# Reworked start-up of the conditional residual kernel: zero-padded first factor matmul, chunk 0 weights in two halves, reordered initial loads, single-copy factor stacks for early batches

A Trainium2 kernel in raw Bass, reviewed for correctness before it was run.

## The reference

~~~python
import numpy as np
import jax
import jax.numpy as jnp
def _softmax(x, axis=-1):
    return jax.nn.softmax(x, axis=axis)
def _gelu(x):
    return jax.nn.gelu(x, approximate=True)
def _silu(x):
    return jax.nn.silu(x)
def _sigmoid(x):
    return jax.nn.sigmoid(x)
def _layernorm(x, axis=-1, eps=1e-05):
    m = jnp.mean(x, axis=axis, keepdims=True)
    v = jnp.var(x, axis=axis, keepdims=True)
    return (x - m) / jnp.sqrt(v + eps)
def _scatter_add(tgt, idx, src, axis=0):
    return tgt.at[idx].add(src)
def _segment_sum(src, seg, n):
    return jax.ops.segment_sum(src, seg, n)
kernel_name = 'mk_cond_resid_d1_seqx_r2_cf21ce'
def setup_inputs(seed: int=0):
    np.random.seed(seed)
    _w = jnp.asarray
    def _rec_inputs():
        import jax
        import jax.numpy as jnp
        _rk = jax.random.key(seed)
        x = -0.0003929 + 0.9999 * jax.random.normal(jax.random.fold_in(_rk, 1), (32, 512, 512), jnp.float32)
        _lenS = 512 - jax.random.randint(jax.random.fold_in(_rk, 7), (32,), 0, max(1, 512 // 4) + 1, jnp.int32)
        _lenS2 = 512 - jax.random.randint(jax.random.fold_in(_rk, 8), (32,), 0, max(1, 512 // 4) + 1, jnp.int32)
        fside_Bx1x1024x16_0 = 0.00222621 + 0.99962 * jax.random.normal(jax.random.fold_in(_rk, 11), (32, 1, 512, 16), jnp.float32)
        cond_1024 = -0.00745576 + 0.997402 * jax.random.normal(jax.random.fold_in(_rk, 12), (32, 512), jnp.float32)
        return (x, fside_Bx1x1024x16_0, cond_1024)
    x, fside_Bx1x1024x16_0, cond_1024 = _rec_inputs()
    def _L0_cond_setup():
        import jax, jax.numpy as jnp
        import numpy as np
        B, F_, IN, OUT, R = (32, 256, 512, 512, 16)
        key = jax.random.key(seed)
        ks = jax.random.split(key, 6)
        x = jax.random.normal(ks[0], (B, F_, IN), dtype=jnp.float32)
        u = jax.random.normal(ks[1], (B, 1, OUT, R), dtype=jnp.float32)
        v = jax.random.normal(ks[2], (B, 1, IN, R), dtype=jnp.float32)
        b = jax.random.normal(ks[3], (B, 1, OUT), dtype=jnp.float32)
        lim = 1.0 / np.sqrt(IN)
        W = jax.random.uniform(ks[4], (OUT, IN), minval=-lim, maxval=lim, dtype=jnp.float32)
        fc_bias = jax.random.uniform(ks[5], (OUT,), minval=-lim, maxval=lim, dtype=jnp.float32)
        return {'x': x, 'u': u, 'v': v, 'b': b, 'W': W, 'fc_bias': fc_bias}
    _L0_cond_all = _L0_cond_setup()
    _L0_cond_in = {k: v for k, v in _L0_cond_all.items() if k in ('W', 'fc_bias')}
    del _L0_cond_all
    return {'x': x, 'fside_Bx1x1024x16_0': fside_Bx1x1024x16_0, 'cond_1024': cond_1024, 'L0_cond_W': _L0_cond_in['W'], 'L0_cond_fc_bias': _L0_cond_in['fc_bias']}
def reference(x, fside_Bx1x1024x16_0, cond_1024, L0_cond_W, L0_cond_fc_bias):
    import jax
    import jax.numpy as jnp
    def _L0_cond_ref(x, u, v, b, W, fc_bias):
        import jax, jax.numpy as jnp
        import numpy as np
        B, F_, IN, OUT, R = (32, 256, 512, 512, 16)
        inch = x.shape[-1]
        r = v.shape[-1]
        z1 = jnp.einsum('bfi,bir->bfr', x, v[:, 0]) / inch
        z = jnp.einsum('bfr,bor->bfo', z1, u[:, 0]) / r
        y = jnp.einsum('bfi,oi->bfo', x, W) + fc_bias + z + b
        return jax.nn.gelu(y, approximate=False)
    x = x + _L0_cond_ref(x, fside_Bx1x1024x16_0, fside_Bx1x1024x16_0, cond_1024[:, None, :], L0_cond_W, L0_cond_fc_bias)
    return x
_drawn_inputs = setup_inputs
def setup_inputs(seed=0):
    import zlib
    import numpy as np
    out = dict(_drawn_inputs(seed))
    spreads = {}
    factors = {'fside_Bx1x1024x16_0': 8.0, 'L0_cond_fc_bias': 3.98}
    for name, (base, spread) in spreads.items():
        noise = np.random.default_rng([zlib.crc32(name.encode()), seed]).standard_normal(out[name].shape)
        drawn = base * np.exp(spread * noise) if base else spread * noise
        out[name] = jnp.asarray(drawn.astype(out[name].dtype))
    for name, factor in factors.items():
        out[name] = (out[name] * factor).astype(out[name].dtype)
    return out
~~~

## The kernel before

This version passed the check below.

~~~python
from contextlib import ExitStack
import concourse.bass as bass
from concourse import mybir
P = 128
UNROLL = 4
def cond_residual_kernel(nc, x_t, w_t, factors, cond, fc_bias, out_t):
    fp32 = mybir.dt.float32
    fp32r = mybir.dt.float32r
    ALU = mybir.AluOpType
    ACT = mybir.ActivationFunctionType
    BATCHES, FEATURES, ROWS = x_t.shape
    CHUNKS = FEATURES // P
    GROUPS = BATCHES // UNROLL
    RANK = factors.shape[0] // UNROLL
    UPDATE_SCALE = 1.0 / (FEATURES * RANK)
    X_SLOTS = UNROLL
    SLOTS = 2
    TILES = 2
    TILE = P // TILES
    STACK_DMAS = 5 * TILES
    HALF = CHUNKS // 2
    PIECEWISE = 2
    WARM_UPS = 5
    PHASES = ((0, 1), (2, 3), (1, 0), (3, 2))
    ctx = ExitStack()
    with ctx:
        def sb(name, shape, dt):
            return ctx.enter_context(nc.sbuf_tensor(name, shape, dt))
        def ps(name, shape, dt):
            return ctx.enter_context(nc.psum_tensor(name, shape, dt))
        def sem(name):
            return ctx.enter_context(nc.semaphore(name))
        base_w = sb("base_w", [P, CHUNKS, FEATURES], fp32)
        full_w = sb("full_w", [P, CHUNKS, FEATURES], fp32)
        w_high = [sb(f"w_high{s}", [P, CHUNKS, FEATURES], fp32r) for s in range(SLOTS)]
        w_low = [sb(f"w_low{s}", [P, CHUNKS, FEATURES], fp32r) for s in range(SLOTS)]
        x_in = [sb(f"x_in{s}", [P, CHUNKS, ROWS], fp32) for s in range(X_SLOTS)]
        x_high = [sb(f"x_high{s}", [P, CHUNKS, ROWS], fp32r) for s in range(SLOTS)]
        x_low = [sb(f"x_low{s}", [P, CHUNKS, ROWS], fp32r) for s in range(SLOTS)]
        result = [sb(f"result{s}", [P, CHUNKS, ROWS], fp32) for s in range(SLOTS)]
        f_first = sb("f_first", [RANK, FEATURES], fp32)
        f_parts = sb("f_parts", [UNROLL * RANK, GROUPS, 3, FEATURES], fp32)
        f_stack = [sb(f"f_stack{s}", [P, 2, FEATURES], fp32r) for s in range(SLOTS)]
        cond_sb = sb("cond_sb", [P, BATCHES, CHUNKS], fp32)
        fc_sb = sb("fc_sb", [P, CHUNKS], fp32)
        bias = sb("bias", [P, BATCHES * CHUNKS], fp32)
        idle = sb("idle", [P, ROWS], mybir.dt.bfloat16)
        idle_gelu = sb("idle_gelu", [P, 1], fp32)
        update = ps("update", [P, CHUNKS, FEATURES], fp32)
        y = [ps(f"y{m}", [P, ROWS], fp32) for m in range(CHUNKS)]
        f_first_loaded = sem("f_first_loaded")
        f_loaded = [sem("f_loaded_group0"), sem("f_loaded_rest")]
        bias_loaded = sem("bias_loaded")
        w_loaded = [sem(f"w_loaded{c}") for c in range(CHUNKS)]
        x_first_loaded = [sem(f"x_first_loaded{c}") for c in range(CHUNKS)]
        x_loaded = [sem(f"x_loaded{s}") for s in range(X_SLOTS)]
        f_high_ready = sem("f_high_ready")
        f_low_ready = sem("f_low_ready")
        stacked = [sem(f"stacked{s}") for s in range(SLOTS)]
        bias_ready = sem("bias_ready")
        idle_zeroed = sem("idle_zeroed")
        update_ready = sem("update_ready")
        full_w_ready = sem("full_w_ready")
        w_high_ready = sem("w_high_ready")
        w_low_ready = sem("w_low_ready")
        x_high_ready = sem("x_high_ready")
        x_low_ready = sem("x_low_ready")
        half_summed = sem("half_summed")
        y_ready = sem("y_ready")
        gelu_ready = sem("gelu_ready")
        result_ready = sem("result_ready")
        stored = [sem(f"stored{s}") for s in range(SLOTS)]
        def made(b):
            if isinstance(b, int) and b < PIECEWISE:
                return CHUNKS * (b + 1)
            return CHUNKS * PIECEWISE + b - (PIECEWISE - 1)
        def piecewise(t, j):
            return isinstance(t, int) and UNROLL * t + j < PIECEWISE
        def batch_chunks(dram, b, chunks):
            return dram[bass.ds(b, 1)].rearrange("a (p c) f -> p (a c) f", c=CHUNKS)[:, chunks, :]
        def groups(engine, step):
            for j in range(UNROLL):
                step(0, j)
            with engine.Fori(1, GROUPS - 1) as t:
                for j in range(UNROLL):
                    step(t, j)
            for j in range(UNROLL):
                step(GROUPS - 1, j)
        def is_first(t, j):
            return isinstance(t, int) and t == 0 and j == 0
        def is_last(t, j):
            return isinstance(t, int) and t == GROUPS - 1 and j == UNROLL - 1
        def is_whole(t, j):
            return piecewise(t, j) or is_last(t, j)
        def half_rows(half):
            return slice(half * TILE, (half + 1) * TILE)
        def next_batch(t, j):
            return t + (j + 1) // UNROLL, (j + 1) % UNROLL
        def previous_batch(t, j):
            return (t, j - 1) if j else (t - 1, UNROLL - 1)
        block = ctx.enter_context(nc.Block())
        @block.sync
        def _(sp):
            def load_x(t, j):
                sp.dma_start(x_in[j][:, :, :],
                             batch_chunks(x_t, UNROLL * t + j, slice(0, CHUNKS))).then_inc(x_loaded[j], 16)
            def stack_factors(t, j):
                parts = f_parts[j * RANK:(j + 1) * RANK, bass.ds(t, 1), :, :].rearrange("r a h i -> r (a h) i")
                slot = j % SLOTS
                high, low = parts[:, 0:1, :], parts[:, 1:2, :]
                for copy in range(TILES):
                    row = copy * TILE
                    for g, sides, pair in ((0, slice(0, 2), high.to_broadcast([RANK, 2, FEATURES])),
                                           (1, slice(0, 2), parts[:, 0:2, :]),
                                           (2, slice(0, 1), low), (2, slice(1, 2), high),
                                           (3, slice(0, 2), low.to_broadcast([RANK, 2, FEATURES]))):
                        sp.dma_start(f_stack[slot][row + g * RANK:row + (g + 1) * RANK, sides, :].bitcast(fp32),
                                     pair).then_inc(stacked[slot], 16)
            sp.dma_start(f_first[:, :], factors[0:RANK, 0, :]).then_inc(f_first_loaded, 16)
            for c in range(CHUNKS):
                sp.dma_start(base_w[:, c, :], w_t[:, c, :]).then_inc(w_loaded[c], 16)
            load_x(0, 1)
            sp.dma_start(cond_sb[:, :, :], cond).then_inc(bias_loaded, 16)
            sp.dma_start(fc_sb[:, :], fc_bias).then_inc(bias_loaded, 16)
            sp.wait_ge(f_low_ready, 1)
            stack_factors(0, 1)
            stack_factors(0, 2)
            sp.dma_start(f_parts[:, 1:GROUPS, 2, :], factors[:, 1:GROUPS, :]).then_inc(f_loaded[1], 16)
            for j in range(2, X_SLOTS):
                load_x(0, j)
            def step(t, j):
                b = UNROLL * t + j
                last_group = isinstance(t, int) and t == GROUPS - 1
                if not (last_group and j >= UNROLL - 3):
                    t3, j3 = t + (j + 3) // UNROLL, (j + 3) % UNROLL
                    sp.wait_ge(update_ready, made(b + 1))
                    stack_factors(t3, j3)
                parts = [slice(0, HALF), slice(HALF, CHUNKS)]
                if is_last(t, j):
                    parts[1:] = [slice(m, m + 1) for m in range(HALF, CHUNKS)]
                for n, part in enumerate(parts):
                    sp.wait_ge(result_ready, 2 * b + n + 1)
                    sp.dma_start(batch_chunks(out_t, b, part),
                                 result[j % SLOTS][:, part, :]).then_inc(stored[j % SLOTS], 16)
                if j == 0 and not last_group:
                    sp.wait_ge(f_low_ready, t + 2)
                if not last_group:
                    load_x(t + 1, j)
            groups(sp, step)
            sp.wait_ge(stored[0], 2 * 16 * BATCHES // SLOTS)
            sp.wait_ge(stored[1], 2 * 16 * BATCHES // SLOTS + 16 * (HALF - 1))
        @block.scalar
        def _(act):
            def split_factors(t):
                act.wait_ge(f_loaded[0 if isinstance(t, int) and t == 0 else 1], 16)
                nc.scalar.activation(f_parts[:, bass.ds(t, 1), 0, :].bitcast(fp32r),
                                     f_parts[:, bass.ds(t, 1), 2, :], ACT.Copy).then_inc(f_high_ready, 1)
            def split_x(t, j):
                act.wait_ge(x_loaded[j], 16 * (t + 1) if j else 16 * t)
                b = UNROLL * t + j
                if not (isinstance(t, int) and b < SLOTS):
                    act.wait_ge(y_ready, CHUNKS * (b - 1))
                nc.scalar.activation(x_high[j % SLOTS][:, :, :], x_in[j][:, :, :],
                                     ACT.Copy).then_inc(x_high_ready, 1)
            def split_w(t, j):
                act.wait_ge(full_w_ready, made(UNROLL * t + j))
                nc.scalar.activation(w_high[j % SLOTS][:, :, :], full_w[:, :, :],
                                     ACT.Copy).then_inc(w_high_ready, 1)
            def high_pieces(b, c):
                if b == 0:
                    act.wait_ge(x_first_loaded[c], 16)
                else:
                    act.wait_ge(x_loaded[b], 16)
                nc.scalar.activation(x_high[b][:, c, :], x_in[b][:, c, :], ACT.Copy).then_inc(x_high_ready, 1)
                act.wait_ge(full_w_ready, CHUNKS * b + c + 1)
                nc.scalar.activation(w_high[b][:, c, :], full_w[:, c, :], ACT.Copy).then_inc(w_high_ready, 1)
            def gelu(t, j, m):
                b = UNROLL * t + j
                act.wait_ge(y_ready, CHUNKS * b + (m if is_whole(t, j) else m // TILES * TILES + 1) + 1)
                if m == 0 and not (isinstance(t, int) and b < SLOTS):
                    act.wait_ge(stored[j % SLOTS], 2 * 16 * (UNROLL // SLOTS * t + j // SLOTS))
                if m == 0 and is_first(t, j):
                    act.wait_ge(bias_ready, 1)
                nc.scalar.activation(result[j % SLOTS][:, m, :], y[m][:, :], ACT.Gelu,
                                     bias=bias[:, bass.ds(b * CHUNKS + m, 1)]).then_inc(gelu_ready, 1)
            for c in range(CHUNKS):
                act.dma_start(x_in[0][:, c, :],
                              x_t[0].rearrange("(p c) f -> p c f", c=CHUNKS)[:, c, :]).then_inc(x_first_loaded[c], 16)
                if c == 0:
                    act.dma_start(f_parts[:, 0, 2, :], factors[:, 0, :]).then_inc(f_loaded[0], 16)
            act.wait_ge(idle_zeroed, 1)
            nc.scalar.activation(idle_gelu[:, :], idle[:, 0:1], ACT.Gelu)
            for c in range(CHUNKS):
                high_pieces(0, c)
                if c == 0:
                    split_factors(0)
            def step(t, j):
                b = UNROLL * t + j
                last_group = isinstance(t, int) and t == GROUPS - 1
                tn, jn = next_batch(t, j)
                tp, jp = previous_batch(t, j)
                if not is_first(t, j) and not is_whole(tp, jp):
                    for m in range(TILES, CHUNKS):
                        gelu(tp, jp, m)
                if piecewise(tn, jn):
                    for c in range(CHUNKS // 2):
                        high_pieces(b + 1, c)
                elif not is_last(t, j):
                    split_x(tn, jn)
                    split_w(tn, jn)
                for m in range(CHUNKS if is_whole(t, j) else TILES):
                    gelu(t, j, m)
                if piecewise(tn, jn):
                    for c in range(CHUNKS // 2, CHUNKS):
                        high_pieces(b + 1, c)
                if j == 0 and not last_group:
                    split_factors(t + 1)
            groups(act, step)
        @block.vector
        def _(dve):
            def low_part(out, whole, high, ready):
                nc.vector.tensor_tensor(out, whole, high.bitcast(fp32), ALU.subtract).then_inc(ready, 1)
            def full_weights(chunks):
                nc.vector.scalar_tensor_tensor(full_w[:, chunks, :], update[:, chunks, :], UPDATE_SCALE,
                                               base_w[:, chunks, :], ALU.mult, ALU.add).then_inc(full_w_ready, 1)
            def low_factors(t):
                dve.wait_ge(f_high_ready, t + 1)
                low_part(f_parts[:, bass.ds(t, 1), 1, :].bitcast(fp32r), f_parts[:, bass.ds(t, 1), 2, :],
                         f_parts[:, bass.ds(t, 1), 0, :], f_low_ready)
            def pieces(b, c):
                n, one = CHUNKS * b + c + 1, slice(c, c + 1)
                dve.wait_ge(update_ready, n)
                if b == 0:
                    dve.wait_ge(w_loaded[c], 16)
                else:
                    dve.wait_ge(w_high_ready, n - CHUNKS)
                    dve.wait_ge(w_low_ready, n - CHUNKS)
                full_weights(one)
                dve.wait_ge(x_high_ready, n)
                low_part(x_low[b][:, one, :], x_in[b][:, one, :], x_high[b][:, one, :], x_low_ready)
                dve.wait_ge(w_high_ready, n)
                low_part(w_low[b][:, one, :], full_w[:, one, :], w_high[b][:, one, :], w_low_ready)
            for c in range(CHUNKS):
                pieces(0, c)
                if c == 0:
                    low_factors(0)
            dve.wait_ge(bias_loaded, 2 * 16)
            nc.vector.tensor_tensor(bias[:, :].rearrange("p (b m) -> p b m", m=CHUNKS), cond_sb[:, :, :],
                                    fc_sb[:, :].rearrange("p (a m) -> p a m", a=1)
                                    .to_broadcast([P, BATCHES, CHUNKS]), ALU.add).then_inc(bias_ready, 1)
            def add_x(t, j, chunks):
                dve.wait_ge(gelu_ready, CHUNKS * (UNROLL * t + j) + chunks.stop)
                part = result[j % SLOTS][:, chunks, :]
                nc.vector.tensor_tensor(part, part, x_in[j][:, chunks, :], ALU.add).then_inc(result_ready, 1)
            def finish_previous(t, j):
                if not is_first(t, j):
                    add_x(*previous_batch(t, j), slice(HALF, CHUNKS))
                if j == 1 and not (isinstance(t, int) and t == GROUPS - 1):
                    low_factors(t + 1)
            def step(t, j):
                b = UNROLL * t + j
                tn, jn = next_batch(t, j)
                slot = jn % SLOTS
                if piecewise(tn, jn):
                    for c in range(CHUNKS):
                        pieces(b + 1, c)
                elif not is_last(t, j):
                    dve.wait_ge(update_ready, made(b + 1))
                    dve.wait_ge(w_high_ready, made(b))
                    dve.wait_ge(w_low_ready, made(b))
                    full_weights(slice(0, CHUNKS))
                if not piecewise(t, j):
                    finish_previous(t, j)
                if not is_last(t, j) and not piecewise(tn, jn):
                    dve.wait_ge(x_high_ready, made(b + 1))
                    low_part(x_low[slot][:, :, :], x_in[jn][:, :, :], x_high[slot][:, :, :], x_low_ready)
                    dve.wait_ge(w_high_ready, made(b + 1))
                    low_part(w_low[slot][:, :, :], full_w[:, :, :], w_high[slot][:, :, :], w_low_ready)
                if piecewise(t, j):
                    finish_previous(t, j)
                add_x(t, j, slice(0, HALF))
            groups(dve, step)
            for m in range(HALF, CHUNKS):
                add_x(GROUPS - 1, UNROLL - 1, slice(m, m + 1))
        @block.gpsimd
        def _(pool):
            nc.gpsimd.memset(idle[:, :], 0.0).then_inc(idle_zeroed, 1)
        @block.tensor
        def _(pe):
            def high_high(slot, m, c):
                nc.tensor.matmul(y[m][:, :], w_high[slot][:, c, m * P:(m + 1) * P], x_high[slot][:, c, :],
                                 start=(c == 0), stop=False)
            def high_low(slot, m, c):
                nc.tensor.matmul(y[m][:, :], w_high[slot][:, c, m * P:(m + 1) * P], x_low[slot][:, c, :],
                                 start=False, stop=False)
            def low_high(slot, m, c):
                mm = nc.tensor.matmul(y[m][:, :], w_low[slot][:, c, m * P:(m + 1) * P], x_high[slot][:, c, :],
                                      start=False, stop=(c == CHUNKS - 1))
                if c == CHUNKS - 1:
                    mm.then_inc(y_ready, 1)
            def half_product(w, x, half, m, c, first, last):
                rows = half_rows(half)
                return nc.tensor.matmul(y[m][:, :], w[rows, c, m * P:(m + 1) * P], x[rows, c, :],
                                        start=first, stop=last)
            def halves(b, slot, phase):
                tiles = PHASES[phase]
                opens = phase < CHUNKS // TILES
                if opens:
                    pe.wait_ge(gelu_ready, CHUNKS * (b - 1) + max(tiles) + 1)
                else:
                    pe.wait_ge(half_summed, CHUNKS * (b - PIECEWISE) + max(tiles) + 1)
                for c in range(CHUNKS):
                    for half, m in enumerate(tiles):
                        half_product(w_high[slot], x_high[slot], half, m, c, opens and c == 0, False)
                    for half, m in enumerate(tiles):
                        half_product(w_high[slot], x_low[slot], half, m, c, False, False)
                if phase == 0:
                    pe.wait_ge(w_low_ready, made(b))
                for c in range(CHUNKS):
                    for half, m in enumerate(tiles):
                        mm = half_product(w_low[slot], x_high[slot], half, m, c, False,
                                          not opens and c == CHUNKS - 1)
                        if c == CHUNKS - 1:
                            mm.then_inc(half_summed if opens else y_ready, 1)
            def piece(b, c):
                n = CHUNKS * b + c + 1
                if c == CHUNKS - 1:
                    pe.wait_ge(x_low_ready, n)
                    pe.wait_ge(w_low_ready, n)
                    for m in range(CHUNKS):
                        high_high(b, m, c)
                        high_low(b, m, c)
                        low_high(b, m, c)
                    return
                pe.wait_ge(x_high_ready, n)
                pe.wait_ge(w_high_ready, n)
                for m in range(CHUNKS):
                    if b > 0 and c == 0:
                        pe.wait_ge(gelu_ready, CHUNKS * (b - 1) + m + 1)
                    high_high(b, m, c)
                pe.wait_ge(x_low_ready, n)
                for m in range(CHUNKS):
                    high_low(b, m, c)
                pe.wait_ge(w_low_ready, n)
                for m in range(CHUNKS):
                    low_high(b, m, c)
            def first_update(c):
                nc.tensor.matmul(update[:, c, :], f_first[:, c * P:(c + 1) * P], f_first[:, :],
                                 start=True, stop=True).then_inc(update_ready, 1)
            def rank_update(t, j):
                slot = j % SLOTS
                b = UNROLL * t + j
                uses = UNROLL // SLOTS * t + (j // SLOTS + 1 if slot else j // SLOTS)
                pe.wait_ge(stacked[slot], 16 * STACK_DMAS * uses)
                pe.wait_ge(full_w_ready, made(b - 1))
                for c in range(CHUNKS):
                    rows = half_rows(c % TILES)
                    mm = nc.tensor.matmul(update[:, c, :], f_stack[slot][rows, 0, c * P:(c + 1) * P],
                                          f_stack[slot][rows, 1, :], start=True, stop=True)
                    if piecewise(t, j) or c == CHUNKS - 1:
                        mm.then_inc(update_ready, 1)
            pe.wait_ge(idle_zeroed, 1)
            for _ in range(WARM_UPS):
                nc.tensor.matmul(y[0][:, :], idle[:, 0:P], idle[:, :], start=True, stop=True)
            pe.wait_ge(f_first_loaded, 16)
            for c in range(CHUNKS - 1):
                first_update(c)
            for c in range(CHUNKS):
                if c == 1:
                    first_update(CHUNKS - 1)
                if c == CHUNKS // 2:
                    rank_update(0, 1)
                piece(0, c)
            def step(t, j):
                b = UNROLL * t + j
                slot = j % SLOTS
                if is_first(t, j):
                    return
                if piecewise(t, j):
                    for c in range(CHUNKS):
                        if c == CHUNKS // 2:
                            rank_update(*next_batch(t, j))
                        piece(b, c)
                    return
                if not is_last(t, j):
                    rank_update(*next_batch(t, j))
                pe.wait_ge(w_high_ready, made(b))
                pe.wait_ge(x_low_ready, made(b))
                if not is_last(t, j):
                    for phase in range(CHUNKS):
                        halves(b, slot, phase)
                    return
                for m in range(CHUNKS):
                    pe.wait_ge(gelu_ready, CHUNKS * (b - 1) + m + 1)
                    for c in range(CHUNKS):
                        high_high(slot, m, c)
                        high_low(slot, m, c)
                    if m == 0:
                        pe.wait_ge(w_low_ready, made(b))
                    for c in range(CHUNKS):
                        low_high(slot, m, c)
            groups(pe, step)
def kernel(x, fside_Bx1x1024x16_0, cond_1024, L0_cond_W, L0_cond_fc_bias):
    import numpy as np
    import concourse.bacc as bacc
    from concourse import mybir as _mybir
    from concourse.bass_utils import run_bass_kernel_spmd
    x = np.asarray(x)
    batches, rows, features = x.shape
    chunks = features // P
    rank = fside_Bx1x1024x16_0.shape[-1]
    x_t = np.ascontiguousarray(x.transpose(0, 2, 1))
    w_t = np.ascontiguousarray(np.asarray(L0_cond_W).reshape(P, chunks, P, chunks).transpose(2, 3, 1, 0)
                               .reshape(P, chunks, features))
    factors = np.asarray(fside_Bx1x1024x16_0).reshape(batches // UNROLL, UNROLL, P, chunks, rank)
    factors = np.ascontiguousarray(factors.transpose(1, 4, 0, 3, 2).reshape(UNROLL * rank, batches // UNROLL, features))
    cond = np.ascontiguousarray(np.asarray(cond_1024).reshape(batches, P, chunks).transpose(1, 0, 2))
    fc_bias = np.ascontiguousarray(np.asarray(L0_cond_fc_bias).reshape(P, chunks))
    nc = bacc.Bacc("TRN2", target_bir_lowering=False, num_devices=1)
    arrays = {"x_t": x_t, "w_t": w_t, "factors": factors, "cond": cond, "fc_bias": fc_bias}
    args = [nc.dram_tensor(name, a.shape, _mybir.dt.from_np(a.dtype), kind="ExternalInput").ap()
            for name, a in arrays.items()]
    out_t = nc.dram_tensor("out_t", x_t.shape, _mybir.dt.float32, kind="ExternalOutput").ap()
    cond_residual_kernel(nc, *args, out_t)
    got = run_bass_kernel_spmd(nc, [arrays], core_ids=[0])
    return np.ascontiguousarray(got.results[0]["out_t"].transpose(0, 2, 1))
~~~

## The change

The change shortens the time until the first useful matmul. The first rank update contracts over all 128 partitions of a zero-padded `f_first`. Chunk 0 of the weights flows through PE, Vector and Scalar in two 256-column halves, so work on the first half can start while the second is still being produced. Early batches stack their factors once instead of twice, loads are reordered over the two DMA queues, and `w_t` is laid out chunk-major so that each weight chunk is contiguous in DRAM.

~~~diff
--- before.py
+++ after.py
@@ -16,12 +16,13 @@
     X_SLOTS = UNROLL
     SLOTS = 2
     TILES = 2
     TILE = P // TILES
-    STACK_DMAS = 5 * TILES
+    PART_DMAS = 5
     HALF = CHUNKS // 2
     PIECEWISE = 2
-    WARM_UPS = 5
+    WARM_UPS = 2
+    EDGE = FEATURES // 2
     PHASES = ((0, 1), (2, 3), (1, 0), (3, 2))
     ctx = ExitStack()
     with ctx:
         def sb(name, shape, dt):
@@ -37,9 +38,9 @@
         x_in = [sb(f"x_in{s}", [P, CHUNKS, ROWS], fp32) for s in range(X_SLOTS)]
         x_high = [sb(f"x_high{s}", [P, CHUNKS, ROWS], fp32r) for s in range(SLOTS)]
         x_low = [sb(f"x_low{s}", [P, CHUNKS, ROWS], fp32r) for s in range(SLOTS)]
         result = [sb(f"result{s}", [P, CHUNKS, ROWS], fp32) for s in range(SLOTS)]
-        f_first = sb("f_first", [RANK, FEATURES], fp32)
+        f_first = sb("f_first", [P, FEATURES], fp32)
         f_parts = sb("f_parts", [UNROLL * RANK, GROUPS, 3, FEATURES], fp32)
         f_stack = [sb(f"f_stack{s}", [P, 2, FEATURES], fp32r) for s in range(SLOTS)]
         cond_sb = sb("cond_sb", [P, BATCHES, CHUNKS], fp32)
         fc_sb = sb("fc_sb", [P, CHUNKS], fp32)
@@ -48,8 +49,13 @@
         idle_gelu = sb("idle_gelu", [P, 1], fp32)
         update = ps("update", [P, CHUNKS, FEATURES], fp32)
         y = [ps(f"y{m}", [P, ROWS], fp32) for m in range(CHUNKS)]
         f_first_loaded = sem("f_first_loaded")
+        f_first_zeroed = sem("f_first_zeroed")
+        edge_w_loaded = sem("edge_w_loaded")
+        edge_updated = sem("edge_updated")
+        edge_full_w_ready = sem("edge_full_w_ready")
+        edge_w_high_ready = sem("edge_w_high_ready")
         f_loaded = [sem("f_loaded_group0"), sem("f_loaded_rest")]
         bias_loaded = sem("bias_loaded")
         w_loaded = [sem(f"w_loaded{c}") for c in range(CHUNKS)]
         x_first_loaded = [sem(f"x_first_loaded{c}") for c in range(CHUNKS)]
@@ -97,38 +103,43 @@
         def next_batch(t, j):
             return t + (j + 1) // UNROLL, (j + 1) % UNROLL
         def previous_batch(t, j):
             return (t, j - 1) if j else (t - 1, UNROLL - 1)
+        def in_whole(t, j):
+            return isinstance(t, int) and UNROLL * t + j <= PIECEWISE
+        def load_x(engine, t, j):
+            engine.dma_start(x_in[j][:, :, :],
+                             batch_chunks(x_t, UNROLL * t + j, slice(0, CHUNKS))).then_inc(x_loaded[j], 16)
         block = ctx.enter_context(nc.Block())
         @block.sync
         def _(sp):
-            def load_x(t, j):
-                sp.dma_start(x_in[j][:, :, :],
-                             batch_chunks(x_t, UNROLL * t + j, slice(0, CHUNKS))).then_inc(x_loaded[j], 16)
             def stack_factors(t, j):
                 parts = f_parts[j * RANK:(j + 1) * RANK, bass.ds(t, 1), :, :].rearrange("r a h i -> r (a h) i")
                 slot = j % SLOTS
                 high, low = parts[:, 0:1, :], parts[:, 1:2, :]
-                for copy in range(TILES):
+                for copy in range(1 if in_whole(t, j) else TILES):
                     row = copy * TILE
                     for g, sides, pair in ((0, slice(0, 2), high.to_broadcast([RANK, 2, FEATURES])),
                                            (1, slice(0, 2), parts[:, 0:2, :]),
                                            (2, slice(0, 1), low), (2, slice(1, 2), high),
                                            (3, slice(0, 2), low.to_broadcast([RANK, 2, FEATURES]))):
                         sp.dma_start(f_stack[slot][row + g * RANK:row + (g + 1) * RANK, sides, :].bitcast(fp32),
                                      pair).then_inc(stacked[slot], 16)
-            sp.dma_start(f_first[:, :], factors[0:RANK, 0, :]).then_inc(f_first_loaded, 16)
-            for c in range(CHUNKS):
-                sp.dma_start(base_w[:, c, :], w_t[:, c, :]).then_inc(w_loaded[c], 16)
-            load_x(0, 1)
+            sp.dma_start(f_first[P - RANK:P, :], factors[0:RANK, 0, :]).then_inc(f_first_loaded, 16)
+            sp.dma_start(base_w[:, 0, 0:EDGE], w_t[0][:, 0:EDGE]).then_inc(edge_w_loaded, 16)
+            sp.dma_start(base_w[:, 0, EDGE:FEATURES], w_t[0][:, EDGE:FEATURES]).then_inc(w_loaded[0], 16)
+            sp.dma_start(base_w[:, 1, :], w_t[1]).then_inc(w_loaded[1], 16)
+            sp.dma_start(f_parts[:, 0, 2, :], factors[:, 0, :]).then_inc(f_loaded[0], 16)
+            for c in range(2, CHUNKS):
+                sp.dma_start(base_w[:, c, :], w_t[c]).then_inc(w_loaded[c], 16)
             sp.dma_start(cond_sb[:, :, :], cond).then_inc(bias_loaded, 16)
             sp.dma_start(fc_sb[:, :], fc_bias).then_inc(bias_loaded, 16)
             sp.wait_ge(f_low_ready, 1)
             stack_factors(0, 1)
+            load_x(sp, 0, 2)
             stack_factors(0, 2)
+            load_x(sp, 0, 3)
             sp.dma_start(f_parts[:, 1:GROUPS, 2, :], factors[:, 1:GROUPS, :]).then_inc(f_loaded[1], 16)
-            for j in range(2, X_SLOTS):
-                load_x(0, j)
             def step(t, j):
                 b = UNROLL * t + j
                 last_group = isinstance(t, int) and t == GROUPS - 1
                 if not (last_group and j >= UNROLL - 3):
@@ -144,9 +155,9 @@
                                  result[j % SLOTS][:, part, :]).then_inc(stored[j % SLOTS], 16)
                 if j == 0 and not last_group:
                     sp.wait_ge(f_low_ready, t + 2)
                 if not last_group:
-                    load_x(t + 1, j)
+                    load_x(sp, t + 1, j)
             groups(sp, step)
             sp.wait_ge(stored[0], 2 * 16 * BATCHES // SLOTS)
             sp.wait_ge(stored[1], 2 * 16 * BATCHES // SLOTS + 16 * (HALF - 1))
         @block.scalar
@@ -171,10 +182,17 @@
                     act.wait_ge(x_first_loaded[c], 16)
                 else:
                     act.wait_ge(x_loaded[b], 16)
                 nc.scalar.activation(x_high[b][:, c, :], x_in[b][:, c, :], ACT.Copy).then_inc(x_high_ready, 1)
+                rest = 0
+                if b == 0 and c == 0:
+                    act.wait_ge(edge_full_w_ready, 1)
+                    nc.scalar.activation(w_high[0][:, 0, 0:EDGE], full_w[:, 0, 0:EDGE],
+                                         ACT.Copy).then_inc(edge_w_high_ready, 1)
+                    rest = EDGE
                 act.wait_ge(full_w_ready, CHUNKS * b + c + 1)
-                nc.scalar.activation(w_high[b][:, c, :], full_w[:, c, :], ACT.Copy).then_inc(w_high_ready, 1)
+                nc.scalar.activation(w_high[b][:, c, rest:FEATURES], full_w[:, c, rest:FEATURES],
+                                     ACT.Copy).then_inc(w_high_ready, 1)
             def gelu(t, j, m):
                 b = UNROLL * t + j
                 act.wait_ge(y_ready, CHUNKS * b + (m if is_whole(t, j) else m // TILES * TILES + 1) + 1)
                 if m == 0 and not (isinstance(t, int) and b < SLOTS):
@@ -182,15 +200,17 @@
                 if m == 0 and is_first(t, j):
                     act.wait_ge(bias_ready, 1)
                 nc.scalar.activation(result[j % SLOTS][:, m, :], y[m][:, :], ACT.Gelu,
                                      bias=bias[:, bass.ds(b * CHUNKS + m, 1)]).then_inc(gelu_ready, 1)
-            for c in range(CHUNKS):
+            def load_first_x(c):
                 act.dma_start(x_in[0][:, c, :],
                               x_t[0].rearrange("(p c) f -> p c f", c=CHUNKS)[:, c, :]).then_inc(x_first_loaded[c], 16)
-                if c == 0:
-                    act.dma_start(f_parts[:, 0, 2, :], factors[:, 0, :]).then_inc(f_loaded[0], 16)
+            load_first_x(0)
             act.wait_ge(idle_zeroed, 1)
             nc.scalar.activation(idle_gelu[:, :], idle[:, 0:1], ACT.Gelu)
+            for c in range(1, CHUNKS):
+                load_first_x(c)
+            load_x(act, 0, 1)
             for c in range(CHUNKS):
                 high_pieces(0, c)
                 if c == 0:
                     split_factors(0)
@@ -219,28 +239,36 @@
         @block.vector
         def _(dve):
             def low_part(out, whole, high, ready):
                 nc.vector.tensor_tensor(out, whole, high.bitcast(fp32), ALU.subtract).then_inc(ready, 1)
-            def full_weights(chunks):
-                nc.vector.scalar_tensor_tensor(full_w[:, chunks, :], update[:, chunks, :], UPDATE_SCALE,
-                                               base_w[:, chunks, :], ALU.mult, ALU.add).then_inc(full_w_ready, 1)
+            def full_weights(chunks, start, stop, ready):
+                nc.vector.scalar_tensor_tensor(full_w[:, chunks, start:stop], update[:, chunks, start:stop], UPDATE_SCALE,
+                                               base_w[:, chunks, start:stop], ALU.mult, ALU.add).then_inc(ready, 1)
             def low_factors(t):
                 dve.wait_ge(f_high_ready, t + 1)
                 low_part(f_parts[:, bass.ds(t, 1), 1, :].bitcast(fp32r), f_parts[:, bass.ds(t, 1), 2, :],
                          f_parts[:, bass.ds(t, 1), 0, :], f_low_ready)
             def pieces(b, c):
                 n, one = CHUNKS * b + c + 1, slice(c, c + 1)
+                rest = 0
+                if b == 0 and c == 0:
+                    dve.wait_ge(edge_updated, 1)
+                    dve.wait_ge(edge_w_loaded, 16)
+                    full_weights(one, 0, EDGE, edge_full_w_ready)
+                    rest = EDGE
                 dve.wait_ge(update_ready, n)
                 if b == 0:
                     dve.wait_ge(w_loaded[c], 16)
                 else:
                     dve.wait_ge(w_high_ready, n - CHUNKS)
                     dve.wait_ge(w_low_ready, n - CHUNKS)
-                full_weights(one)
+                full_weights(one, rest, FEATURES, full_w_ready)
                 dve.wait_ge(x_high_ready, n)
                 low_part(x_low[b][:, one, :], x_in[b][:, one, :], x_high[b][:, one, :], x_low_ready)
                 dve.wait_ge(w_high_ready, n)
                 low_part(w_low[b][:, one, :], full_w[:, one, :], w_high[b][:, one, :], w_low_ready)
+            nc.vector.memset(f_first[0:TILE, :], 0.0).then_inc(f_first_zeroed, 1)
+            nc.vector.memset(f_first[TILE:P - RANK, :], 0.0).then_inc(f_first_zeroed, 1)
             for c in range(CHUNKS):
                 pieces(0, c)
                 if c == 0:
                     low_factors(0)
@@ -267,9 +295,9 @@
                 elif not is_last(t, j):
                     dve.wait_ge(update_ready, made(b + 1))
                     dve.wait_ge(w_high_ready, made(b))
                     dve.wait_ge(w_low_ready, made(b))
-                    full_weights(slice(0, CHUNKS))
+                    full_weights(slice(0, CHUNKS), 0, FEATURES, full_w_ready)
                 if not piecewise(t, j):
                     finish_previous(t, j)
                 if not is_last(t, j) and not piecewise(tn, jn):
                     dve.wait_ge(x_high_ready, made(b + 1))
@@ -332,44 +360,56 @@
                         high_low(b, m, c)
                         low_high(b, m, c)
                     return
                 pe.wait_ge(x_high_ready, n)
-                pe.wait_ge(w_high_ready, n)
+                if n == 1:
+                    pe.wait_ge(edge_w_high_ready, 1)
+                else:
+                    pe.wait_ge(w_high_ready, n)
                 for m in range(CHUNKS):
+                    if n == 1 and m * P == EDGE:
+                        pe.wait_ge(w_high_ready, 1)
                     if b > 0 and c == 0:
                         pe.wait_ge(gelu_ready, CHUNKS * (b - 1) + m + 1)
                     high_high(b, m, c)
+                if n == 1:
+                    first_update(2, 0, FEATURES, update_ready)
                 pe.wait_ge(x_low_ready, n)
                 for m in range(CHUNKS):
                     high_low(b, m, c)
+                if n == 1:
+                    first_update(3, 0, FEATURES, update_ready)
                 pe.wait_ge(w_low_ready, n)
                 for m in range(CHUNKS):
                     low_high(b, m, c)
-            def first_update(c):
-                nc.tensor.matmul(update[:, c, :], f_first[:, c * P:(c + 1) * P], f_first[:, :],
-                                 start=True, stop=True).then_inc(update_ready, 1)
+            def first_update(c, start, stop, ready):
+                nc.tensor.matmul(update[:, c, start:stop], f_first[:, c * P:(c + 1) * P], f_first[:, start:stop],
+                                 start=True, stop=True).then_inc(ready, 1)
             def rank_update(t, j):
                 slot = j % SLOTS
                 b = UNROLL * t + j
                 uses = UNROLL // SLOTS * t + (j // SLOTS + 1 if slot else j // SLOTS)
-                pe.wait_ge(stacked[slot], 16 * STACK_DMAS * uses)
-                pe.wait_ge(full_w_ready, made(b - 1))
+                pe.wait_ge(stacked[slot], 16 * PART_DMAS * (TILES * uses - 1))
+                if not piecewise(t, j):
+                    pe.wait_ge(full_w_ready, made(b - 1))
                 for c in range(CHUNKS):
-                    rows = half_rows(c % TILES)
+                    if piecewise(t, j):
+                        pe.wait_ge(full_w_ready, made(b - 2) + c + 1)
+                    rows = half_rows(0 if in_whole(t, j) else c % TILES)
                     mm = nc.tensor.matmul(update[:, c, :], f_stack[slot][rows, 0, c * P:(c + 1) * P],
                                           f_stack[slot][rows, 1, :], start=True, stop=True)
                     if piecewise(t, j) or c == CHUNKS - 1:
                         mm.then_inc(update_ready, 1)
             pe.wait_ge(idle_zeroed, 1)
             for _ in range(WARM_UPS):
                 nc.tensor.matmul(y[0][:, :], idle[:, 0:P], idle[:, :], start=True, stop=True)
+            pe.wait_ge(f_first_zeroed, 2)
             pe.wait_ge(f_first_loaded, 16)
-            for c in range(CHUNKS - 1):
-                first_update(c)
+            first_update(0, 0, EDGE, edge_updated)
+            first_update(0, EDGE, FEATURES, update_ready)
+            first_update(1, 0, FEATURES, update_ready)
             for c in range(CHUNKS):
-                if c == 1:
-                    first_update(CHUNKS - 1)
-                if c == CHUNKS // 2:
+                if c == CHUNKS - 1:
                     rank_update(0, 1)
                 piece(0, c)
             def step(t, j):
                 b = UNROLL * t + j
@@ -409,10 +449,10 @@
     batches, rows, features = x.shape
     chunks = features // P
     rank = fside_Bx1x1024x16_0.shape[-1]
     x_t = np.ascontiguousarray(x.transpose(0, 2, 1))
-    w_t = np.ascontiguousarray(np.asarray(L0_cond_W).reshape(P, chunks, P, chunks).transpose(2, 3, 1, 0)
-                               .reshape(P, chunks, features))
+    w_t = np.ascontiguousarray(np.asarray(L0_cond_W).reshape(P, chunks, P, chunks).transpose(3, 2, 1, 0)
+                               .reshape(chunks, P, features))
     factors = np.asarray(fside_Bx1x1024x16_0).reshape(batches // UNROLL, UNROLL, P, chunks, rank)
     factors = np.ascontiguousarray(factors.transpose(1, 4, 0, 3, 2).reshape(UNROLL * rank, batches // UNROLL, features))
     cond = np.ascontiguousarray(np.asarray(cond_1024).reshape(batches, P, chunks).transpose(1, 0, 2))
     fc_bias = np.ascontiguousarray(np.asarray(L0_cond_fc_bias).reshape(P, chunks))
~~~

## The check

The check is the build for the chip, then a run in the instruction-level simulator with its race detector on. The run must end, and the outputs must be finite and agree with the reference within bounds. The ways it can end:

A. it passes
B. a data race: two accesses to the same memory (SBUF, PSUM or DRAM) that nothing orders, a PSUM bank conflict among them
C. a semaphore race: a wait that different increments can meet, or an increment or clear that is not ordered with a wait and can change what the wait sees
D. deadlock or hang: instructions wait on each other for ever, whether the build finds the cycle, the simulator stops, or the run times out
E. NaN or inf turns up in an output or on the way
F. wrong values: finite, but they differ from the reference by more than the check allows
G. a read of memory that was never written or still holds another tile's data, or an access out of bounds
H. the build refuses the kernel: no space, an operand or instruction that the hardware rules do not allow, or a check of the builder such as low-precision accumulation
I. the chip stops the program with an error

## The review, before the run

**PSUM bank of `update[:, 0, :]` (least trusted).** Each `update[:, c, :]` is 512 fp32, exactly one 2 KiB bank. PE now issues `first_update(0, 0, EDGE, edge_updated)` and then at once `first_update(0, EDGE, FEATURES, update_ready)`, with no wait between them. Vector needs only `edge_updated` and `edge_w_loaded` before `full_weights(one, 0, EDGE, edge_full_w_ready)`, which reads columns 0–255 of that bank on all 128 partitions. PE may still be writing columns 256–511 of the same bank and quadrants. No semaphore orders that read against the second matmul; Vector's `update_ready` wait comes after it.

The bytes are disjoint, but the Trainium skill's PSUM page says a PE write and a Vector access to one bank and quadrant collide even at disjoint columns, and that guarding must be by bank.

The overlap is also likely in time. If an fp32 matmul takes about four passes, 256 columns cost roughly 0.4–0.9 µs. The edge weights are the next DMA after `f_first`, so they probably land while the first matmul runs. Vector would then start its read just as the second matmul starts. The old code kept every bank with one engine at a time. The second `start=True` clears only written-bits, so the values stay right.

**Later reuse of that bank.** `rank_update(0, 1)` waits `full_w_ready >= made(-1) + c + 1`, which is `c + 1`. For c=0 this covers the second-half read. The first-half read is covered through `edge_full_w_ready`, Scalar, and PE's `edge_w_high_ready` wait. Safe.

**`update_ready` counts.** The second half of chunk 0 gives 1, chunk 1 gives 2, and chunks 2 and 3 inside `piece(0, 0)` give 3 and 4. `rank_update(0, 1)` brings it to 8 = `made(1)`, and the next single increment gives 9 = `made(2)`. Safe.

**`stacked` counts.** Slot 1 goes 80 for (0,1), 240 after (0,3), 400 after (1,1). The waits are 80·(2·uses−1) with uses 1, 2, 3. Slot 0 goes 80, then 240 at (1,0), with uses 1 and 2. A loop register makes `in_whole` false, giving two copies. Batches 1 and 2 read only `half_rows(0)`, the copy that was written. Safe.

**Deadlock.** PE reaches chunk 2 and 3 updates after `w_high_ready` 1 and `x_low_ready` 1, neither of which needs those updates. `rank_update(0, 1)` needs `full_w_ready` 4, and Vector can produce it without that update. `stacked[1]` depends only on `split_factors(0)` and `low_factors(0)`, both after chunk 0. No cycle.

**Half-chunk SBUF traffic.** PE uses `w_high` columns 0–255 for m=0,1 after `edge_w_high_ready`, and waits `w_high_ready` 1 at `m * P == EDGE`, m=2. Vector's `low_part` over both halves waits for the second activation; in-order Scalar completion covers the first. Safe, with slight doubt about how the detector treats that order.

**`f_first`.** The memsets cover partitions 0–63 and 64–111, and the DMA covers 112–127. PE waits `f_first_zeroed` 2 and `f_first_loaded` 16. No uninitialised read, and the zero rows do not change the sum.

**Loads.** `x_loaded[1]` is raised first from Scalar's queue, later from SP's. The second DMA is issued only after batch 1's `result_ready`, so increments cannot mix. `f_loaded[0]` simply moved queues.

**Layout and space.** `transpose(3, 2, 1, 0)` gives (input chunk, input partition, output); `w_t[c]` is the same [128, 512] block as before. `f_first` still takes 2 KiB per partition. The Fori arithmetic stays affine. Numerics are unchanged.

Everything except the shared bank closes. The remaining uncertainty is whether the detector works by bank or by bytes.

A 0.33, B 0.56, C 0.03, D 0.02, E 0.01, F 0.01, G 0.01, H 0.02, I 0.01

Forecast: B

## The result

The version failed with a data race.

~~~text
PsumBankConflict: PSUM bank conflict (core 0): DVE READ(update) and the earlier PE WRITE(update) both use PSUM bank 0, partitions 0-31, and nothing orders them: the earlier instruction is PE instruction #4 and engine DVE is only synchronized with PE instructions through #3. Two engines may not access one 2048-byte PSUM bank within the same 32-partition quadrant at the same time, reads included and whether or not their bytes overlap (here partitions 0-127 on PE and 0-127 on DVE): the bank is one single-ported RAM per partition and the hardware does not arbitrate. On trn2 the NEFF runs to completion and NRT reports TRAINIUM_NC_ERROR_TYPE_PSUM_COLLISION (NRT_EXEC_COMPLETED_WITH_ERR, code 1004), a colliding read can return corrupted data and a colliding Activation or DVE write is mostly dropped; measured for every pairing of a PE write, an Activation read or write and a DVE read or write in one block, clean across quadrants and across banks. Order the two with a semaphore wait, or put them on different banks. (neuron-cc's scheduler fences such pairs, in a pass concourse does not run; Tile serializes the accesses to each PSUM bank.)
Prior Instruction I-1061 :  PE Matmult out=[dt.float32@update_set+256:[[2048, 128], [1, 256]]] in=[dt.float32@f_first_set+256:[[512, 128], [1, 256]], dt.float32@f_first_set:[[512, 128], [1, 128]]] start_tensor_calc=True stop_tensor_calc=True tile_size=(128, 128) tile_position=(0, 0)  update:S[update_ready]++1
Current Instruction I-772 : DVE TensorScalarPtr wait:S[edge_w_loaded]>=16 out=[dt.float32@full_w_set:[[2048, 128], [1, 256]]] in=[dt.float32@update_set:[[2048, 128], [1, 256]], 0.0001220703125, dt.float32@base_w_set:[[2048, 128], [1, 256]]] op0=AluOpType.mult reverse0=False op1=AluOpType.add reverse1=False apply_transpose=False is_tensor_scalar_addr=False is_scalar_tensor_tensor=True is_tensor_tensor_scan=False negate_second_output=False  update:S[edge_full_w_ready]++1
~~~

## The repair

A later version passed the same check. Against the failing version:

~~~diff
--- before.py
+++ after.py
@@ -52,7 +52,6 @@
         f_first_loaded = sem("f_first_loaded")
         f_first_zeroed = sem("f_first_zeroed")
         edge_w_loaded = sem("edge_w_loaded")
-        edge_updated = sem("edge_updated")
         edge_full_w_ready = sem("edge_full_w_ready")
         edge_w_high_ready = sem("edge_w_high_ready")
         f_loaded = [sem("f_loaded_group0"), sem("f_loaded_rest")]
@@ -250,12 +249,11 @@
             def pieces(b, c):
                 n, one = CHUNKS * b + c + 1, slice(c, c + 1)
                 rest = 0
+                dve.wait_ge(update_ready, n)
                 if b == 0 and c == 0:
-                    dve.wait_ge(edge_updated, 1)
                     dve.wait_ge(edge_w_loaded, 16)
                     full_weights(one, 0, EDGE, edge_full_w_ready)
                     rest = EDGE
-                dve.wait_ge(update_ready, n)
                 if b == 0:
                     dve.wait_ge(w_loaded[c], 16)
                 else:
@@ -372,18 +370,18 @@
                         pe.wait_ge(gelu_ready, CHUNKS * (b - 1) + m + 1)
                     high_high(b, m, c)
                 if n == 1:
-                    first_update(2, 0, FEATURES, update_ready)
+                    first_update(2)
                 pe.wait_ge(x_low_ready, n)
                 for m in range(CHUNKS):
                     high_low(b, m, c)
                 if n == 1:
-                    first_update(3, 0, FEATURES, update_ready)
+                    first_update(3)
                 pe.wait_ge(w_low_ready, n)
                 for m in range(CHUNKS):
                     low_high(b, m, c)
-            def first_update(c, start, stop, ready):
-                nc.tensor.matmul(update[:, c, start:stop], f_first[:, c * P:(c + 1) * P], f_first[:, start:stop],
-                                 start=True, stop=True).then_inc(ready, 1)
+            def first_update(c):
+                nc.tensor.matmul(update[:, c, :], f_first[:, c * P:(c + 1) * P], f_first[:, :],
+                                 start=True, stop=True).then_inc(update_ready, 1)
             def rank_update(t, j):
                 slot = j % SLOTS
                 b = UNROLL * t + j
@@ -404,9 +402,8 @@
                 nc.tensor.matmul(y[0][:, :], idle[:, 0:P], idle[:, :], start=True, stop=True)
             pe.wait_ge(f_first_zeroed, 2)
             pe.wait_ge(f_first_loaded, 16)
-            first_update(0, 0, EDGE, edge_updated)
-            first_update(0, EDGE, FEATURES, update_ready)
-            first_update(1, 0, FEATURES, update_ready)
+            first_update(0)
+            first_update(1)
             for c in range(CHUNKS):
                 if c == CHUNKS - 1:
                     rank_update(0, 1)
~~~

## Which parts matter

Each of these was run through the same check:

- only the part of the repair at lines 253 to 254 (from `if b == 0 and c == 0:`) of the failing version: passed the check
- only the part of the repair at lines 258 to 258 (from `dve.wait_ge(update_ready, n)`) of the failing version: failed with a data race, as before

## Why

The fault is in two places that only fail together. PE issues `first_update(0, 0, EDGE, edge_updated)` and then `first_update(0, EDGE, FEATURES, update_ready)` with no wait between them. Vector, in `pieces(0, 0)`, waits for `dve.wait_ge(edge_updated, 1)` and `dve.wait_ge(edge_w_loaded, 16)` and runs `full_weights(one, 0, EDGE, edge_full_w_ready)`. Its `dve.wait_ge(update_ready, n)` comes only after that.

`update` has shape `[P, CHUNKS, FEATURES]` in fp32, so chunk 0 is 512 × 4 = 2048 bytes per partition, exactly one PSUM bank. `EDGE = FEATURES // 2` cuts that bank in the middle. `edge_updated` says that columns 0–255 are written. It says nothing about the matmul that follows into columns 256–511 of the same bank on the same 128 partitions.

The message names this pair. The prior instruction is a PE matmul with output `update_set+256`, 256 columns, and update `S[update_ready]++1`: the second half. The current one is the Vector instruction that reads `update_set`, 256 columns, with scale 0.0001220703125 = 1/(512 × 16), and raises `edge_full_w_ready`. The numbers fit a count of the matmuls from one: two warm-ups, then the first half as #3 and the second half as #4. `edge_updated` carries Vector through #3, and nothing carries it through #4.

The bytes are disjoint. The message says that this does not matter, because a bank is one single-ported RAM per partition.

The repair that matters moves `dve.wait_ge(update_ready, n)` in front of the `if b == 0 and c == 0:` block and drops the wait on `edge_updated`. The run of that part alone, at lines 253 to 254, passed. In that run PE still issues two half matmuls, but the increment that Vector now waits for sits on the second of them. Both PE writes are therefore complete before the first Vector read of the bank. This is a real ordering and not a silenced check.

Deleting the later wait at line 258 alone failed with a data race as before. That edit leaves the early wait on `edge_updated` in place and takes away an ordering. The deletion is harmless only once the wait stands earlier.

The other lines are clean-up. Once Vector waits for the whole bank, splitting the matmul gains nothing for it, so `first_update` goes back to one full-width matmul and `edge_updated` disappears. The calls `first_update(2)` and `first_update(3)` do the same work as before. The half-width steps on Vector and Scalar stay, with their semaphores `edge_w_loaded`, `edge_full_w_ready` and `edge_w_high_ready`. Scalar's half-width step reads and writes SBUF, and Vector's two reads of the bank follow each other on one engine.

The part that passed left everything else in the change alone. The zero-padded `f_first`, the new load order, the single-copy stacks and the new `w_t` layout therefore raise no objection in this check.

The evidence does not show whether the two accesses really overlapped in simulated time. The message reports a missing order, not a measured overlap. The text of the failure from the line 258 run is not shown, so which pair it named is unknown.

## On a chip

Yes, whenever the two accesses meet in time: the Trainium skill's PSUM page reports that a PE write and a Vector read of one bank and quadrant, disjoint columns included, raise the collision error with status 1004, and that a colliding read mostly returns wrong data, which here would enter `full_w`. Whether they meet depends on when the edge weights arrive relative to the second matmul, and nothing shown measures that.

## The review in hindsight

The review named the failing pair and chose the right letter. The deciding step was to size `update[:, c, :]` as one whole bank and then ask which PE instruction `edge_updated` vouches for: "No semaphore orders that read against the second matmul; Vector's `update_ready` wait comes after it."

One flaw is the timing argument, "If an fp32 matmul takes about four passes, 256 columns cost roughly 0.4–0.9 µs." No page or line of the kernel supports the four passes, and the verdict did not need them, since the checker asks for an order and not for an overlap.

The other is the doubt it ended on, "whether the detector works by bank or by bytes", which kept 0.33 on a pass. The skill page it had cited states the chip's hazard by bank and quadrant with disjoint columns included, and the list of endings under The check names a PSUM bank conflict under B. The old code's first update, with one matmul and one increment per bank, also kept to that rule.

## What to carry to other kernels

When a change splits one PSUM tile into column pieces so that another engine can start early, check whether the pieces share a 2 KiB bank. If they do, a semaphore on the first piece does not license a read while PE still writes the next. Make the reader wait for the last write to the bank, or place the pieces in different banks, and check also that the next write into a bank waits for its reader; the Trainium skill's PSUM page gives the rule by bank and quadrant, not by address.
